# A change to a kernel

A Trainium2 kernel in raw Bass. Each change is traced through the code before it is run; then its result is given, and at the end why.

## The kernel

This version passes the check below. Parts that the changes do not touch are left out, as marked.

~~~python
import struct
from contextlib import ExitStack
import concourse.bass as bass
from concourse import mybir
F32 = mybir.dt.float32
BF16 = mybir.dt.bfloat16
U16 = mybir.dt.uint16
U32 = mybir.dt.uint32
I32 = mybir.dt.int32
ALU = mybir.AluOpType
ACT = mybir.ActivationFunctionType
AX = mybir.AxisListType
P = 128
B, C, H, W = 4, 128, 32, 32
N = H * W
TILES = B * N // P
HEADS, HD = 8, 16
# ... lines 18 to 22 left out
class Stage(ExitStack):
    def __init__(self, nc):
        super().__init__()
        self.nc, self.sems = nc, []
# ... lines 27 to 31 left out
        for sem in self.sems:
# ... lines 33 to 35 left out
class Chain:
    def __init__(self, eng, sem, base=0):
        self.eng, self.sem, self.base, self.n = eng, sem, base, 0
    def __call__(self, ins):
        self.n += 1
        ins.then_inc(self.sem, 1)
        self.eng.wait_ge(self.sem, self.base + self.n)
# ... lines 43 to 51 left out
class Machine:
    def __init__(self, nc, ctx, ins):
        self.nc, self.ctx, self.ins = nc, ctx, ins
        self.xc = self.sb("x_channels", [P, B, N], F32)
        self.tt = self.xc[:].rearrange("p b (t c) -> p (b t) c", c=C)
        self.xnT = self.sb("normalised_channels", [P, B, N], F32)
        self.ident = self.sb("ident", [P, P], F32)
        self.identb = self.sb("identb", [P, P], BF16)
        self.sums_out, self.sums_in, self.inverse_out, self.inverse_in, self.gathered = (
            nc.alloc_semaphore(x) for x in ("sums_out", "sums_in", "inverse_out", "inverse_in", "gathered"))
        self.rounds = 0
        self.scattered, self.fetched = nc.alloc_semaphore("scattered"), [nc.alloc_semaphore(f"fetched{i}") for i in range(8)]
    def sb(self, name, shape, dt, ctx=None):
        return (ctx or self.ctx).enter_context(self.nc.sbuf_tensor(name, shape, dt))
    def psum(self, name, shape, ctx):
        return ctx.enter_context(self.nc.psum_tensor(f"{name}_bank", shape, F32))
    def sem(self, name, ctx):
        return ctx.semaphore(name)
def make_identities(m):
    nc = m.nc
    with Stage(nc) as ctx:
        zeroed, made, loaded = (m.sem(f"i_{x}", ctx) for x in ("zeroed", "made", "loaded"))
# ... lines 74 to 79 left out
        def _(pool):
# ... lines 81 to 83 left out
            for one in (m.ident, m.identb):
                pool.affine_select(out=one[:], in_=one[:], compare_op=ALU.not_equal, fill=1.0, base=0,
                                   pattern=[[-1, P]], channel_multiplier=1).then_inc(made, 1)
            pool.wait_ge(made, 2)
def group_norm(m, name, out_of, eps=1e-5):
    nc = m.nc
    with Stage(nc) as ctx:
        sb = lambda n, s, dt=F32: m.sb(f"{name}_{n}", s, dt, ctx)
# ... lines 92 to 94 left out
        loaded, ready, summed, rooted, dve_step = (m.sem(f"{name}_{x}", ctx) for x in ("loaded", "ready", "summed", "rooted", "dve"))
# ... lines 96 to 132 left out
def token_norm(m, name, keep=None, collected=None, eps=1e-5):
    nc = m.nc
    G = 4
    GROUPS = TILES // G
    with Stage(nc) as ctx:
        sb = lambda n, s, dt=F32: m.sb(f"{name}_{n}", s, dt, ctx)
# ... lines 139 to 143 left out
        added, spread, ready, rooted, normed, turned, taken, dve_step = (
            m.sem(f"{name}_{x}", ctx) for x in ("added", "spread", "ready", "rooted", "normed", "turned", "taken", "dve"))
        block = ctx.enter_context(nc.Block())
        @block.gpsimd
        def _(pool):
            if collected is not None:
                picks, routed = collected
                for t in range(TILES):
                    for i, slots in enumerate(picks.slots):
                        pool.indirect_dma_start(out=got[:, t, i, :], out_offset=None, in_=routed.y,
                                                in_offset=bass.IndirectOffsetOnAxis(ap=slots[:, t:t + 1], axis=0)).then_inc(m.fetched[t // G], 16)
        @block.vector
        def _(dve):
            step = Chain(dve, dve_step)
            step(dve.memset(epsb[:], eps))
            def add_experts(g):
                dve.wait_ge(m.fetched[g], 2 * G * 16)
                for i in range(2):
                    if i == 1:
                        dve.wait_ge(added, (2 * g + 1) * G)
                    for t in range(g * G, (g + 1) * G):
                        dve.scalar_tensor_tensor(out=m.tt[:, t, :], in0=got[:, t, i, :], scalar=collected[0].weight[:, t, i:i + 1], in1=m.tt[:, t, :],
                                                 op0=ALU.mult, op1=ALU.add).then_inc(added, 1)
                dve.wait_ge(added, (2 * g + 2) * G)
            for g in range(GROUPS + 1):
# ... lines 169 to 178 left out
                if g >= 1:
# ... lines 180 to 183 left out
                    for t in range(before.start, before.stop):
                        dve.tensor_scalar(xn[:, t, :], m.tt[:, t, :], mv[:, t, 0:1], rstd[:, t:t + 1], ALU.subtract, ALU.mult).then_inc(normed, 1)
        @block.scalar
        def _(act):
            for g in range(GROUPS + 1):
# ... lines 189 to 191 left out
                if g >= 1:
                    act.wait_ge(turned, g)
                    act.activation(m.xnT[:].rearrange("p b n -> p (b n)")[:, (g - 1) * G * P:g * G * P], ps[(g - 1) % 2][:], ACT.Copy).then_inc(taken, 1)
            act.wait_ge(taken, GROUPS)
        @block.tensor
        def _(pe):
            for g in range(GROUPS):
                if g >= 2:
                    pe.wait_ge(taken, g - 1)
                pe.wait_ge(normed, G * (g + 1))
# ... lines 202 to 208 stand in the diff
        sb = lambda n, s, dt=F32: m.sb(f"{name}_{n}", s, dt, ctx)
        w = sb("w", [P, 3, C])
        bqk, bvb = sb("bqk", [P, 2]), sb("bvb", [P, C])
        xs, q, k, v = sb("xs", [P, N]), sb("q", [P, N]), sb("k", [P, N]), sb("v", [P, T, C])
        neg, rows, inv = sb("neg", [P, T]), sb("rows", [P, T]), sb("inv", [P, T])
        prob, probT = [sb(f"prob{i}", [P, N]) for i in range(2)], [sb(f"probT{i}", [P, T, P]) for i in range(2)]
        out = [sb(f"out{i}", [P, C]) for i in range(2)]
        tril = sb("tril", [P, P]) if causal else None
        s_ps = [m.psum(f"{name}_s{i}", [P, N], ctx) for i in range(2)]
        t_ps = m.psum(f"{name}_t", [P, T, P], ctx)
        o_ps = m.psum(f"{name}_o", [P, 512], ctx)
        r_ps = m.psum(f"{name}_r", [P, 512], ctx)
        names = ("loaded", "staged", "qk_made", "v_made", "qk_kept", "v_kept", "scored", "maxed", "exped", "masked", "turned", "turn_kept",
                 "mixed", "inverted", "scaled", "out_turned", "added", "dve", "held")
# ... lines 223 to 228 stand in the diff
        def _(sp):
            for i, x in enumerate((wq, wk, wv)):
                sp.dma_start(w[:, i, :], x).then_inc(S["loaded"], 16)
            if not causal:
                sp.dma_start(bqk[:, 0:1], bq.rearrange("(c o) -> c o", o=1)).then_inc(S["loaded"], 16)
                sp.dma_start(bqk[:, 1:2], bk.rearrange("(c o) -> c o", o=1)).then_inc(S["loaded"], 16)
                sp.dma_start(bvb[:], bv.rearrange("(o c) -> o c", o=1).broadcast_to((P, C))).then_inc(S["loaded"], 16)
# ... lines 236 to 251 stand in the diff
            def project(b, i):
                pe.wait_ge(S["staged"], b + 1)
                if not isinstance(b, int) or b > 0:
                    pe.wait_ge(S["exped"], b * T - 1 + i)
                    if causal:
                        pe.wait_ge(S["masked"], b * T - 1 + i)
# ... lines 258 to 266 left out
            def attend(b, further):
                pe.wait_ge(S["qk_kept"], 2 * b + 2)
                def scores(t):
                    if t >= 2:
                        pe.wait_ge(S["exped"], b * T + t - 1)
                        if causal:
                            pe.wait_ge(S["masked"], b * T + t - 1)
# ... lines 274 to 281 left out
                def mix(t):
                    pe.wait_ge(S["turn_kept"], b * T + t + 1)
                    if t >= 1:
                        pe.wait_ge(S["added" if causal else "scaled"], b * T + t)
# ... lines 286 to 292 left out
                for t in range(T):
                    pe.wait_ge(S["masked" if causal else "exped"], b * T + t + 1)
# ... lines 295 to 298 left out
                    last.then_inc(S["turned"], 1)
# ... lines 300 to 317 left out
        def _(act):
            act.wait_ge(S["loaded"], 16 * (4 if causal else 6))
            def scale_out(b, t):
# ... lines 321 to 324 left out
                act.activation(out[t % 2][:], o_ps[:, 0:C], ACT.Copy, scale=inv[:, t:t + 1]).then_inc(S["scaled"], 1)
            def keep_turned(b, t):
                act.wait_ge(S["turned"], b * T + t + 1)
# ... lines 328 to 337 left out
            def attend(b, further):
                def exponentials(t):
                    act.wait_ge(S["maxed"], b * T + t + 1)
                    if t >= 2:
                        act.wait_ge(S["turned"], b * T + t - 1)
                    if causal:
                        act.activation(prob[t % 2][:, 0:width(t)], s_ps[t % 2][:, 0:width(t)], ACT.Exp, bias=neg[:, t:t + 1], scale=scale).then_inc(S["exped"], 1)
                    else:
                        act.activation(prob[t % 2][:], s_ps[t % 2][:], ACT.Exp, bias=neg[:, t:t + 1], accum_out=rows[:, t:t + 1]).then_inc(S["exped"], 1)
# ... lines 347 to 359 left out
            with act.Fori(0, B - 1) as b:
                attend(b, True)
            attend(B - 1, False)
        @block.vector
        def _(dve):
            dve.wait_ge(S["loaded"], 16 * (4 if causal else 6))
            def add_turned(b, t):
                dve.wait_ge(S["out_turned"], b * T + t + 1)
# ... lines 368 to 374 stand in the diff
                    dve.tensor_copy(v[:], t_ps[:]).then_inc(S["v_kept"], 1)
                else:
                    dve.tensor_tensor(v[:], t_ps[:], bvb[:].rearrange("p (o c) -> p o c", o=1).broadcast_to((P, T, C)), ALU.add).then_inc(S["v_kept"], 1)
                def maximum(t):
                    dve.wait_ge(S["scored"], b * T + t + 1)
                    if causal:
                        step(dve.tensor_reduce(neg[:, t:t + 1], s_ps[t % 2][:], AX.X, ALU.max))
                        dve.tensor_scalar(neg[:, t:t + 1], neg[:, t:t + 1], -scale, None, ALU.mult).then_inc(S["maxed"], 1)
                    else:
                        dve.tensor_reduce(neg[:, t:t + 1], s_ps[t % 2][:], AX.X, ALU.max, negate=True).then_inc(S["maxed"], 1)
                def add_output(t):
                    dve.wait_ge(S["mixed"], b * T + t + 1)
                    tile = at(m.xc, b)[:, t * C:(t + 1) * C]
                    dve.scalar_tensor_tensor(out=tile, in0=o_ps[:, 0:C], scalar=inv[:, t:t + 1], in1=tile, op0=ALU.mult,
                                             op1=ALU.add).then_inc(S["added"], 1)
                def mask(t):
                    dve.wait_ge(S["exped"], b * T + t + 1)
                    pr, n = prob[t % 2], width(t)
                    step(dve.tensor_tensor(pr[:, n - P:n], pr[:, n - P:n], tril[:], ALU.mult))
                    dve.scalar_tensor_tensor(out=pr[:, 0:n], in0=s_ps[t % 2][:, 0:n], scalar=0.0, in1=pr[:, 0:n], op0=ALU.not_equal,
                                             op1=ALU.mult, accum_out=rows[:, t:t + 1]).then_inc(S["masked"], 1)
                def invert(t):
                    if causal:
                        dve.wait_ge(S["masked"], b * T + t + 1)
                        step(dve.tensor_scalar(inv[:, t:t + 1], rows[:, t:t + 1], 1e-9, None, ALU.add))
# ... lines 400 to 405 stand in the diff
                    mask(0)
                for t in range(T):
                    if causal and t + 1 < T:
                        mask(t + 1)
                    if not causal:
                        dve.wait_ge(S["turned"], b * T + t + 1)
                        if t >= 2:
                            dve.wait_ge(S["mixed"], b * T + t - 1)
# ... lines 414 to 419 stand in the diff
                    elif t >= 2:
                        add_turned(b, t - 2)
# ... lines 422 to 427 stand in the diff
    G = 4
    with Stage(nc) as ctx:
        ps = [m.psum(f"{name}_ps{i}", [P, G * P], ctx) for i in range(4)]
        turned, taken, stored = (m.sem(f"{name}_{x}", ctx) for x in ("turned", "taken", "stored"))
        block = ctx.enter_context(nc.Block())
# ... lines 433 to 435 left out
        def _(pe):
            for g in range(GROUPS):
# ... lines 438 to 441 left out
                last.then_inc(turned, 1)
        @block.vector
        def _(dve):
            for g in range(GROUPS):
                dve.wait_ge(turned, g + 1)
                dve.tensor_copy(flat_x[:, g * G * P:(g + 1) * G * P], ps[g % 4][:]).then_inc(taken, 1)
        if out is not None:
            @block.sync
            def _(sp):
                for b in range(B):
                    sp.wait_ge(taken, (b + 1) * GROUPS // B)
                    sp.dma_start(out[b].rearrange("c h w -> c (h w)"), m.xc[:, b, :]).then_inc(stored, 16)
                sp.wait_ge(stored, B * 16)
class HeadScratch:
    def __init__(self, nc, name, n):
        self.together = n <= 256
        shape = [3, P, B, n] if self.together else [B, 3, P, n]
        self.q, self.k = (nc.dram_tensor(f"{name}_{x}_parts", shape, BF16, kind="Internal").ap() for x in "qk")
        self.v = nc.dram_tensor(f"{name}_v", [B, min(P, n), n // min(P, n), HEADS * SLOT], F32, kind="Internal").ap()
# ... lines 461 to 467 left out
def many_heads_attention(m, name, n, scratch, out, scale, bias_parts=None, ahead=None):
    nc = m.nc
    TN, CH = min(P, n), min(512, n)
    T, NH, NC = n // TN, n // CH, n // CH
# ... lines 472 to 485 left out
    with Stage(nc) as ctx:
        sb = lambda nm, s, dt=F32: m.sb(f"{name}_{nm}", s, dt, ctx)
# ... lines 488 to 496 left out
            sums_dram = nc.dram_tensor(f"{name}_sums_d", [4, n], F32, kind="Internal").ap()
            inverse_dram = nc.dram_tensor(f"{name}_inverse_d", [4, n], F32, kind="Internal").ap()
# ... lines 499 to 506 left out
        scored, exped, mixed, kept, dve_step = (m.sem(f"{name}_{x}", ctx) for x in ("scored", "exped", "mixed", "kept", "dve"))
# ... lines 508 to 544 left out
        def _(sp):
            def load_qk(b, s, loaded):
                for parts, dram, slots in ((qs, scratch.q, Q_PART), (ks, scratch.k, K_PART)):
                    for slot, level in enumerate(slots):
                        rows = slice(slot * HD, (slot + 1) * HD)
# ... lines 550 to 565 left out
            def rows(b, c):
# ... lines 567 to 606 left out
        def _(pe):
# ... lines 608 to 616 left out
            def emit(b, slots):
# ... lines 618 to 660 left out
                for k in range(slots):
# ... lines 662 to 669 left out
                    turned, at_ = behind(b, k, 1)
# ... lines 671 to 720 left out
        def _(dve):
            def emit(b, slots):
# ... lines 723 to 758 left out
                def divide_chunk(of, c):
                    s, h = c // NH, c % NH
                    hold(dve, kept, of * CPB + c + 1, held_dve)
                    part, sums = out[:, s, of, h * CH:(h + 1) * CH], wide[1][:, 0:CH]
# ... lines 763 to 769 left out
                for k in range(slots):
# ... lines 771 to 773 left out
                    turned, place = behind(b, k, 1)
# ... lines 775 to 791 left out
class ScaleWeights:
    def __init__(self, m, ctx, i, ins):
        self.wqk, self.wv = m.sb(f"scale{i}_wqk", [P, 2, C], F32, ctx), m.sb(f"scale{i}_wv", [P, C], F32, ctx)
        self.bqk, self.bv = m.sb(f"scale{i}_bqk", [P, 2], F32, ctx), m.sb(f"scale{i}_bv", [P, C], F32, ctx)
        self.diag = m.sb(f"scale{i}_diag", [P, 9, P], F32, ctx)
        self.loaded = m.sem(f"scale{i}_loaded", ctx)
        self.w, self.b = ins["L1_conv_pw_w"][i], ins["L1_conv_pw_b"][i]
# ... lines 799 to 805 left out
def conv_head_inputs(m, name, sizes, scratch, padded, taps, ins):
# ... lines 807 to 810 left out
    with Stage(nc) as ctx:
        sb = lambda nm, s, dt=F32: m.sb(f"{name}_{nm}", s, dt, ctx)
# ... lines 813 to 821 left out
        diag_made, tapped, src_kept, qk_made, v_made, qk_kept, v_kept, begun, pos_added, cast, left, split, ones, pooled, pool_step = (
            m.sem(f"{name}_{z}", ctx) for z in ("diag_made", "tapped", "src_kept", "qk_made", "v_made", "qk_kept", "v_kept", "begun", "pos_added",
                                                "cast", "left", "split", "ones", "pooled", "pool_step"))
        stored = [m.sem(f"{name}_stored{i}", ctx) for i in range(2)]
# ... lines 826 to 844 left out
        def image(t, r):
            i = ROUNDS[r][0]
            rows = sizes[i] if i == 0 else B * (sizes[i] + 2) - 2
# ... lines 848 to 1023 left out
def head_inputs(m, name, scratch, wq, wk, wv, bq, bk, bv, k_scale):
    nc = m.nc
    n, T, CH = N, N // P, 512
    NC = n // CH
    with Stage(nc) as ctx:
        sb = lambda nm, s, dt=F32: m.sb(f"{name}_{nm}", s, dt, ctx)
# ... lines 1030 to 1035 left out
        ones, loaded, staged, qk_made, v_made, qk_kept, taken, cast, left, split, stored = (
            m.sem(f"{name}_{z}", ctx) for z in ("ones", "loaded", "staged", "qk_made", "v_made", "qk_kept", "taken", "cast", "left", "split", "stored"))
# ... lines 1038 to 1055 left out
        def part(b, i, level):
# ... lines 1057 to 1116 left out
class Picks:
    def __init__(self, m, ctx, name, n_experts):
        self.one_hot = [m.sb(f"{name}_pick{i}", [P, TILES, n_experts], F32, ctx) for i in range(2)]
        self.weight = m.sb(f"{name}_weight", [P, TILES, 2], F32, ctx)
        self.slots = [m.sb(f"{name}_slots{i}", [P, TILES], U32, ctx) for i in range(2)]
def route(m, name, n_experts, gate, gate_bias, picks, combine=None, combineT=None):
    nc = m.nc
    E = n_experts
    with Stage(nc) as ctx:
        sb = lambda nm, s, dt=F32: m.sb(f"{name}_{nm}", s, dt, ctx)
        gw, gb, logits, iota = sb("gw", [P, E]), sb("gb", [P, E]), sb("logits", [P, TILES, E]), sb("iota", [P, E])
        top, index, indexf = sb("top", [P, TILES, 8]), sb("index", [P, TILES, 8], U32), sb("indexf", [P, TILES, 2])
# ... lines 1129 to 1131 left out
        loaded, made, counted, compared, exped, combined, turned, taken, dve_step = (
            m.sem(f"{name}_{x}", ctx) for x in ("loaded", "made", "counted", "compared", "exped", "combined", "turned", "taken", "dve"))
# ... lines 1134 to 1144 left out
        def _(pe):
# ... lines 1146 to 1149 left out
            if combineT is not None:
                pe.wait_ge(combined, 1)
                for g in range(TILES // 4):
# ... lines 1153 to 1156 left out
                    last.then_inc(turned, 1)
# ... lines 1158 to 1162 left out
        def _(dve):
# ... lines 1164 to 1185 left out
            if combine is not None:
                for i, to in enumerate(picks.one_hot):
                    step(dve.tensor_tensor(to[:], to[:], weight[:, :, i:i + 1].broadcast_to((P, TILES, E)), ALU.mult))
                dve.tensor_tensor(combine[:], picks.one_hot[0][:], picks.one_hot[1][:], ALU.add).then_inc(combined, 1)
            if combineT is not None:
                for g in range(TILES // 4):
                    dve.wait_ge(turned, g + 1)
                    dve.tensor_copy(combineT[:, g, :], dT_ps[g % 2][0:E, :]).then_inc(taken, 1)
                dve.wait_ge(taken, TILES // 4)
ROUTED_TILES = 2 * TILES + 16
STEP_TILES = 40
class Routed:
    def __init__(self, m, ctx):
        rows = (ROUTED_TILES + STEP_TILES) * P
        self.x = m.nc.dram_tensor("routed_x", [rows, C], F32, kind="Internal").ap()
        self.y = m.nc.dram_tensor("routed_y", [ROUTED_TILES * P, C], F32, kind="Internal").ap()
        self.tile_expert = m.sb("tile_expert", [1, ROUTED_TILES], I32, ctx)
def clear_routed(sp, pool, routed, zeros, zeroed, cleared):
    if pool is not None:
        pool.memset(zeros[:], 0.0).then_inc(zeroed, 1)
    if sp is not None:
        sp.wait_ge(zeroed, 1)
        rows = routed.x.rearrange("(k p r) c -> k p (r c)", p=P, r=STEP_TILES)
# ... lines 1209 to 1285 stand in the diff
        step(dve.tensor_copy(bias[:], b_ps[0:HEADS, :]))
# ... lines 1287 to 1300 stand in the diff
        self.w12, self.w3 = m.sb("expert_w12", [P, n_experts, 2 * hidden], F32, ctx), m.sb("expert_w3", [P, n_experts, self.chunks, C], F32, ctx)
        self.dram = w1, w2, w3
    def load(self, sp, loaded):
        w1, w2, w3 = self.dram
        sp.dma_start(self.w12[:, :, 0:self.hidden], w1.rearrange("e c h -> c e h")).then_inc(loaded, 16)
        sp.dma_start(self.w12[:, :, self.hidden:], w2.rearrange("e c h -> c e h")).then_inc(loaded, 16)
        sp.dma_start(self.w3[:], w3.rearrange("e (k h) c -> h e k c", k=self.chunks)).then_inc(loaded, 16)
def dispatch_tokens(m, name, picks, routed, xn, weights, beside):
# ... lines 1309 to 1315 stand in the diff
        both, total, scan = sb("both", [P, TILES, E]), sb("total", [P, TILES, E]), [sb(f"scan{i}", [P, TILES, E]) for i in range(2)]
        count, tiles_i, tiles, ends = sb("count", [P, E]), sb("tiles_i", [P, E], I32), sb("tiles", [P, E]), [sb(f"ends{i}", [P, E]) for i in range(2)]
        slotf = sb("slotf", [P, 2, TILES])
        numbers, past, expert = sb("numbers", [1, ROUTED_TILES]), sb("past", [1, ROUTED_TILES, E]), sb("expert", [1, ROUTED_TILES])
        within_ps, total_ps = m.psum(f"{name}_within", [P, TILES, E], ctx), m.psum(f"{name}_total", [P, TILES, E], ctx)
        loaded, ready, counted, numbered, placed, dve_step = (m.sem(f"{name}_{x}", ctx) for x in ("loaded", "ready", "counted", "numbered", "placed", "dve"))
        block = ctx.enter_context(nc.Block())
        @block.sync
        def _(sp):
            sp.dma_start(before[:], m.ins["c_before"]).then_inc(loaded, 16)
# ... lines 1326 to 1331 left out
        def _(pe):
            pe.wait_ge(loaded, 16)
            pe.wait_ge(ready, 2)
            pe.matmul(within_ps[:].rearrange("p t e -> p (t e)"), before[:], both[:].rearrange("p t e -> p (t e)"), start=True, stop=True)
            pe.matmul(total_ps[:].rearrange("p t e -> p (t e)"), ones[:], both[:].rearrange("p t e -> p (t e)"), start=True, stop=True).then_inc(counted, 1)
            beside_tensor(pe)
# ... lines 1338 to 1348 stand in the diff
            pool.wait_ge(m.scattered, 16 * 2 * TILES)
        @block.vector
        def _(dve):
            step = Chain(dve, dve_step)
            dve.tensor_tensor(both[:], picks.one_hot[0][:], picks.one_hot[1][:], ALU.add).then_inc(ready, 1)
            dve.memset(ones[:], 1.0).then_inc(ready, 1)
# ... lines 1355 to 1364 left out
            base, slot = scan[now], scan[1 - now]
# ... lines 1366 to 1392 left out
def routed_experts(m, name, n_experts, weights, routed):
    nc = m.nc
    E, hidden, HC, ST, CHUNK = n_experts, weights.hidden, weights.chunks, STEP_TILES, 5
    w12, w3s = weights.w12, weights.w3
    CHUNKS, STEPS = ST // CHUNK, ROUTED_TILES // ST
    with Stage(nc) as ctx:
        sb = lambda nm, s, dt=F32: m.sb(f"{name}_{nm}", s, dt, ctx)
# ... lines 1400 to 1403 left out
        x_in, y_out = [m.sem(f"{name}_x_in{q}", ctx) for q in range(CHUNKS)], [m.sem(f"{name}_y_out{q}", ctx) for q in range(CHUNKS)]
        x_turned, x_kept, opened, gated, made, turned, kept, mixed, y_kept = (
            m.sem(f"{name}_{x}", ctx) for x in ("x_turned", "x_kept", "opened", "gated", "made", "turned", "kept_", "mixed", "y_kept"))
# ... lines 1407 to 1410 left out
        def _(sp):
            for q in range(CHUNKS):
                sp.dma_start(xs[:, q * CHUNK:(q + 1) * CHUNK, :], x_tiles[:, q * CHUNK:(q + 1) * CHUNK, :]).then_inc(x_in[q], 16)
# ... lines 1414 to 1506 left out
def gelu_experts(m, name, n_experts, w1, b1, w2, b2, combine, combineT, xn):
    nc = m.nc
    E, TG = n_experts, 4
    GROUPS = TILES // TG
    with Stage(nc) as ctx:
        sb = lambda nm, s, dt=F32: m.sb(f"{name}_{nm}", s, dt, ctx)
# ... lines 1513 to 1517 left out
        loaded, staged, opened, made, mixed, biased, bias_added, added = (
            m.sem(f"{name}_{x}", ctx) for x in ("loaded", "staged", "opened", "made", "mixed", "biased", "bias_added", "added"))
# ... lines 1520 to 1585 left out
class Ahead:
    def __init__(self, plain, padded):
        self.plain, self.padded = plain, padded
        self.loads = len(plain) + 8 * len(padded)
    def clear(self, pool, zeroed):
        for to, _ in self.padded:
            pool.memset(to[:], 0.0).then_inc(zeroed, 1)
    def load(self, sp, zeroed, loaded):
        for to, dram in self.plain:
            sp.dma_start(to, dram).then_inc(loaded, 16)
        sp.wait_ge(zeroed, len(self.padded))
        for to, rows in self.padded:
# ... lines 1598 to 1604 left out
    T = N // P
    with Stage(nc) as ctx:
        sb = lambda nm, s, dt=F32: m.sb(f"{name}_{nm}", s, dt, ctx)
# ... lines 1608 to 1643 left out
def fuse_scales(m, name, outs, wp, up2, up4, fb):
    nc = m.nc
    with Stage(nc) as ctx:
        sb = lambda nm, s, dt=F32: m.sb(f"{name}_{nm}", s, dt, ctx)
        s2, s4, f = sb("s2", [P, 2, 256]), sb("s4", [P, 2, 64]), sb("f", [P, 3, C])
        f_ps, ps = m.psum(f"{name}_f", [P, 4, C], ctx), m.psum(f"{name}_ps", [P, N], ctx)
        staged, projected, kept, fused, added = (m.sem(f"{name}_{x}", ctx) for x in ("staged", "projected", "kept_", "fused", "added"))
        block = ctx.enter_context(nc.Block())
        @block.tensor
        def _(pe):
            with pe.Fori(0, B) as b:
# ... lines 1655 to 1665 left out
                pe.wait_ge(kept, 2 * b + 2)
# ... lines 1667 to 1673 left out
        def _(dve):
            dve.sem_inc(added, 1)
            def fuse_batch(b, further):
                dve.wait_ge(projected, b + 1)
                dve.tensor_copy(f[:, 0:2, :], f_ps[:, 0:2, :]).then_inc(kept, 1)
                dve.tensor_copy(f[0:64, 2, :], f_ps[0:64, 2, :]).then_inc(kept, 1)
# ... lines 1680 to 1683 left out
                dve.scalar_tensor_tensor(out=batch, in0=ps[:], scalar=fb[:, 0:1], in1=batch, op0=ALU.add, op1=ALU.add).then_inc(added, 1)
            def stage_coarse(b):
                for to, src in ((s2, outs[1]), (s4, outs[2])):
                    dve.tensor_copy(to[:], src[:, :, bass.ds(b, 1), :].rearrange("p h o n -> p (h o) n")).then_inc(staged, 1)
# ... lines 1688 to 1691 left out
def scaled_attention_block(m, ins):
    nc = m.nc
    sizes = (H, H // 2, H // 4)
    with ExitStack() as outer:
        scratch = [HeadScratch(nc, f"scale{i}", s * s) for i, s in enumerate(sizes)]
        with Stage(nc) as ctx:
# ... lines 1698 to 1701 left out
            with nc.Block() as block:
                @block.sync
                def _(sp):
                    for i in range(3):
                        for j, kind in enumerate(("dw", "pos")):
                            sp.dma_start(taps[i][:, j, 0:9], ins[f"L1_conv_{kind}_w"][i].rearrange("c o y x -> c (o y x)")).then_inc(tap_loaded, 16)
                            sp.dma_start(taps[i][:, j, 9:10], ins[f"L1_conv_{kind}_b"][i].rearrange("(c o) -> c o", o=1)).then_inc(tap_loaded, 16)
# ... lines 1709 to 1718 left out
        for i, s in enumerate(sizes):
            if i == 2:
                wp = [m.sb(f"fuse_w{i}", [P, 2, C], F32, outer) for i in range(3)]
                up2, up4, fb = m.sb("up2", [P, 2, N], F32, outer), m.sb("up4", [64, N], F32, outer), m.sb("fb", [P, 1], F32, outer)
                fusion_w = ins["L1_conv_fusion_w"]
                ahead = Ahead([(up2[:], ins["c_up2"].rearrange("(k p) n -> p k n", p=P)), (up4[:], ins["c_up4"]),
                               (fb[:], ins["L1_conv_fusion_b"].rearrange("(c o) -> c o", o=1))],
                              [(wp[j], fusion_w[j * C:(j + 1) * C, :]) for j in range(3)])
            many_heads_attention(m, f"heads{i}", s * s, scratch[i], outs[i], HD ** -0.5, ahead=ahead if i == 2 else None)
        fuse_scales(m, "fuse", outs, wp, up2, up4, fb)
def hybrid_kernel(nc, ins, out):
# ... lines 1730 to 1737 stand in the diff
        with ExitStack() as layer:
            routed = Routed(m, layer)
            one_head_attention(m, "attn2", ins["L2_attn_WQ"], ins["L2_attn_WK"], ins["L2_attn_WV"], None, None, None, C ** -0.5, True, routed)
# ... lines 1741 to 1747 stand in the diff
                route(m, "route2", 16, ins["L2_ffn_gate_w"], ins["L2_ffn_gate_b"], picks)
                dispatch_tokens(m, "dispatch", picks, routed, xn, weights, beside)
            routed_experts(m, "experts2", 16, weights, routed)
            token_norm(m, "ln4", collected=(picks, routed))
        with ExitStack() as layer:
            heads_out = m.sb("heads_out", [P, 2, B, N], F32, layer)
            scratch = HeadScratch(nc, "edge", N)
            head_inputs(m, "in3", scratch, *(ins[f"L3_attn_{x}"] for x in ("Wq", "Wk", "Wv", "bq", "bk", "bv")), k_scale=HD ** -0.5)
# ... lines 1756 to 1773 left out
def kernel(**inputs):
# ... lines 1775 to 1788 left out
    ins = {}
    for name in arrays:
        arrays[name] = np.ascontiguousarray(arrays[name])
        ins[name] = nc.dram_tensor(name, arrays[name].shape, mybir.dt.from_np(arrays[name].dtype), kind="ExternalInput").ap()
# ... lines 1793 to 1795 left out
~~~

## The check

Each version is built for the chip and then run in the instruction-level simulator with its race detector on. The run must end, and the outputs must be finite and agree with the reference within bounds. A version can fail by a data race, a semaphore race, a deadlock, NaN or inf, wrong values, a read of memory that it has not written, or a refusal by the build. The simulator fills memory that was never written with NaN and refuses most reads of bytes that still belong to an earlier tile.

## Change 1, to the kernel above

~~~diff
--- before.py
+++ after.py
@@ -202,7 +202,7 @@
                 for t in range(G):
                     last = pe.transpose(ps[g % 2][:, t * P:(t + 1) * P], xn[:, g * G + t, :], m.ident[:])
                 last.then_inc(turned, 1)
-def one_head_attention(m, name, wq, wk, wv, bq, bk, bv, scale, causal, routed=None):
+def one_head_attention(m, name, wq, wk, wv, bq, bk, bv, scale, causal, routed=None, search=None):
     nc = m.nc
     T = N // P
     with Stage(nc) as ctx:
@@ -223,6 +223,8 @@
         S = {x: m.sem(f"{name}_{x}", ctx) for x in names}
         zeros = sb("zeros", [P, STEP_TILES * C]) if routed else None
         zeroed, cleared = m.sem(f"{name}_zeroed", ctx), m.sem(f"{name}_cleared", ctx)
+        if search:
+            search.place(ctx)
         block = ctx.enter_context(nc.Block())
         width = lambda t: (t + 1) * P if causal else N
         @block.sync
@@ -236,16 +238,22 @@
             else:
                 sp.dma_start(tril[:], m.ins["c_tril"]).then_inc(S["loaded"], 16)
             sp.wait_ge(S["loaded"], 16 * (4 if causal else 6))
+            if search:
+                search.sync(sp)
             if routed:
                 clear_routed(sp, None, routed, zeros, zeroed, cleared)
         @block.gpsimd
         def _(pool):
+            if search:
+                search.prepare(pool)
             if routed:
                 clear_routed(None, pool, routed, zeros, zeroed, cleared)
             pool.tensor_copy(xs[:], m.xnT[:, 0, :]).then_inc(S["staged"], 1)
             with pool.Fori(0, B - 1) as b:
                 hold(pool, S["v_made"], b + 1, S["held"])
                 pool.tensor_copy(xs[:], at(m.xnT, b + 1)).then_inc(S["staged"], 1)
+            if search:
+                search.gather(pool)
         @block.tensor
         def _(pe):
             pe.wait_ge(S["loaded"], 16 * (4 if causal else 6))
@@ -368,7 +376,7 @@
                 tile = at(m.xc, b)[:, t * P:(t + 1) * P]
                 dve.tensor_tensor(tile, r_ps[:, 0:P], tile, ALU.add).then_inc(S["added"], 1)
             PER = T * 4 if causal else 0
-            with dve.Fori(0, B) as b:
+            for b in range(B):
                 step = Chain(dve, S["dve"], b * PER)
                 dve.wait_ge(S["v_made"], b + 1)
                 if causal:
@@ -400,6 +408,8 @@
                         step(dve.reciprocal(inv[:, t:t + 1], inv[:, t:t + 1]))
                     else:
                         dve.reciprocal(inv[:, t:t + 1], rows[:, t:t + 1]).then_inc(S["inverted"], 1)
+                if search and b == 0:
+                    search.pack(dve)
                 maximum(0)
                 maximum(1)
                 if causal:
@@ -414,6 +424,8 @@
                         dve.tensor_copy(probT[t % 2][:], t_ps[:]).then_inc(S["turn_kept"], 1)
                     if t + 2 < T:
                         maximum(t + 2)
+                    if search and t % 2 == 1:
+                        search.search(dve, b * T // 2 + t // 2)
                     invert(t)
                     if causal:
                         add_output(t)
@@ -422,6 +434,8 @@
                 if not causal:
                     for t in range(T - 2, T):
                         add_turned(b, t)
+                if search and b == B - 1:
+                    search.choose(dve)
                 assert step.n == PER, step.n
 def turn_activations(m, name, out=None):
     nc = m.nc
@@ -1209,77 +1223,98 @@
         for k in range(rows.shape[0]):
             sp.dma_start(rows[k], zeros[:]).then_inc(cleared, 16)
         sp.wait_ge(cleared, 16 * rows.shape[0])
-def edge_bias(m, name, ctx, targets, attributes, we, be, bias_parts):
-    nc = m.nc
-    EDGES = targets.shape[0]
-    CHUNK, KEYS = 8192, N // P
-    CHUNKS = EDGES // CHUNK
+class EdgeSearch:
+    CHUNK, KEYS = 2048, N // P
+    def __init__(self, m, ctx, targets, attributes):
+        self.m, self.targets, self.attributes = m, targets, attributes
+        self.edges = targets.shape[0]
+        self.chunks = self.edges // self.CHUNK
+        K = self.KEYS
+        self.rows = m.sb("edges_rows", [P, K, 4], F32, ctx)
+        self.found = m.sb("edges_found", [P, K], F32, ctx)
+        self.dram = m.nc.dram_tensor("edges_targets", [self.edges], U16, kind="Internal").ap()
+    def place(self, ctx):
+        m, E, K = self.m, self.edges, self.KEYS
+        sb = lambda nm, s, dt=F32: m.sb(f"edges_{nm}", s, dt, ctx)
+        self.raw, self.a, self.c, self.short = sb("raw", [P, E // P], I32), sb("a", [P, E // P]), sb("c", [P, E // P]), sb("short", [P, E // P], U16)
+        self.text = [sb(f"text{i}", [P, self.CHUNK + K], U16) for i in range(2)]
+        self.keys, self.where = sb("keys", [P, K], I32), sb("where", [P, self.chunks, K], U32)
+        self.spot, self.miss, self.best, self.index = sb("spot", [P, self.chunks, K]), sb("miss", [P, self.chunks, K]), sb("best", [P, K]), sb("index", [P, K], U32)
+        self.loaded, self.packed, self.sent, self.keyed, self.keys_set, self.searched, self.indexed, self.ones, self.dve_step = (
+            m.sem(f"edges_{x}", ctx) for x in ("loaded", "packed", "sent", "keyed", "keys_set", "searched", "indexed", "ones", "dve"))
+        self.chunk_in = [m.sem(f"edges_chunk_in{i}", ctx) for i in range(2)]
+    def sync(self, sp):
+        sp.dma_start(self.raw[:], self.targets.rearrange("(p e) -> p e", p=P)).then_inc(self.loaded, 16)
+        sp.wait_ge(self.packed, 1)
+        sp.dma_start(self.dram.rearrange("(p e) -> p e", p=P), self.short[:]).then_inc(self.sent, 16)
+        sp.wait_ge(self.sent, 16)
+        for i in range(self.chunks):
+            if i >= 2:
+                sp.wait_ge(self.searched, i - 1)
+            part = self.dram[i * self.CHUNK:(i + 1) * self.CHUNK].rearrange("(o e) -> o e", o=1).broadcast_to((P, self.CHUNK))
+            sp.dma_start(self.text[i % 2][:, 0:self.CHUNK], part).then_inc(self.chunk_in[i % 2], 16)
+        for i in range(2):
+            sp.wait_ge(self.chunk_in[i], 16 * self.chunks // 2)
+    def prepare(self, pool):
+        pool.memset(self.rows[:, :, 3:4], 1.0).then_inc(self.ones, 1)
+        pool.iota(self.keys[:], pattern=[[P, self.KEYS]], base=0, channel_multiplier=1).then_inc(self.keyed, 1)
+    def gather(self, pool):
+        pool.wait_ge(self.indexed, 1)
+        for r in range(self.KEYS):
+            pool.indirect_dma_start(out=self.rows[:, r, 0:3], out_offset=None, in_=self.attributes,
+                                    in_offset=bass.IndirectOffsetOnAxis(ap=self.index[:, r:r + 1], axis=0)).then_inc(self.m.gathered, 16)
+        pool.wait_ge(self.m.gathered, 16 * self.KEYS)
+        pool.wait_ge(self.ones, 1)
+    def pack(self, dve):
+        step = Chain(dve, self.dve_step)
+        dve.wait_ge(self.loaded, 16)
+        a, c = self.a, self.c
+        step(dve.tensor_copy(a[:], self.raw[:]))
+        step(dve.tensor_scalar(c[:], a[:], 0.0, float(N), ALU.is_lt, ALU.mult))
+        step(dve.tensor_tensor(a[:], a[:], c[:], ALU.add))
+        step(dve.tensor_scalar(c[:], a[:], 0.0, float(2 * N), ALU.is_lt, ALU.mult))
+        step(dve.tensor_scalar(a[:], a[:], 0.0, float(N), ALU.max, ALU.min))
+        step(dve.tensor_tensor(a[:], a[:], c[:], ALU.max))
+        dve.tensor_copy(self.short[:], a[:]).then_inc(self.packed, 1)
+        dve.wait_ge(self.keyed, 1)
+        for i in range(2):
+            dve.tensor_copy(self.text[i][:, self.CHUNK:], self.keys[:]).then_inc(self.keys_set, 1)
+        self.steps = step.n
+    def search(self, dve, i):
+        if i == 0:
+            dve.wait_ge(self.keys_set, 2)
+        dve.wait_ge(self.chunk_in[i % 2], 16 * (i // 2 + 1))
+        text = self.text[i % 2]
+        dve.max_index(self.where[:, i, :], text[:, self.CHUNK:], text[:]).then_inc(self.searched, 1)
+    def choose(self, dve):
+        step = Chain(dve, self.dve_step, self.steps)
+        dve.wait_ge(self.searched, self.chunks)
+        step(dve.tensor_copy(self.spot[:], self.where[:]))
+        step(dve.tensor_scalar(self.miss[:], self.spot[:], float(self.CHUNK), float(2 * self.edges), ALU.is_ge, ALU.mult))
+        for i in range(self.chunks):
+            last = dve.scalar_tensor_tensor(out=self.spot[:, i, :], in0=self.spot[:, i, :], scalar=float(i * self.CHUNK), in1=self.miss[:, i, :], op0=ALU.add, op1=ALU.add)
+        step(last)
+        step(dve.tensor_reduce(self.best[:], self.spot[:].rearrange("p c k -> p k c"), AX.X, ALU.min))
+        step(dve.tensor_scalar(self.found[:], self.best[:], float(self.edges), None, ALU.is_lt))
+        step(dve.tensor_scalar(self.best[:], self.best[:], float(self.edges - 1), None, ALU.min))
+        dve.tensor_copy(self.index[:], self.best[:]).then_inc(self.indexed, 1)
+def edge_bias(m, name, ctx, search, we, be, bias_parts):
+    K = EdgeSearch.KEYS
     sb = lambda nm, s, dt=F32: m.sb(f"{name}_{nm}", s, dt, ctx)
-    raw, a, c_, short = sb("raw", [P, EDGES // P], I32), sb("a", [P, EDGES // P]), sb("c", [P, EDGES // P]), sb("short", [P, EDGES // P], U16)
-    text = [sb(f"text{i}", [P, CHUNK + KEYS], U16) for i in range(2)]
-    keys, where = sb("keys", [P, KEYS], I32), sb("where", [P, CHUNKS, KEYS], U32)
-    place, miss, best, found, index = sb("place", [P, CHUNKS, KEYS]), sb("miss", [P, CHUNKS, KEYS]), sb("best", [P, KEYS]), sb("found", [P, KEYS]), sb("index", [P, KEYS], U32)
-    rows, rowsT, wb = sb("rows", [P, KEYS, 4]), sb("rowsT", [4, N]), sb("wb", [4, HEADS])
+    rows, rowsT, wb = search.rows, sb("rowsT", [4, N]), sb("wb", [4, HEADS])
     bias, rest, parts = sb("bias", [HEADS, N]), sb("rest", [HEADS, N]), sb("parts", [HEADS, 3, N], BF16)
     ps, b_ps = m.psum(f"{name}_ps", [P, N], ctx), m.psum(f"{name}_b", [P, N], ctx)
-    dram = nc.dram_tensor(f"{name}_targets", [EDGES], U16, kind="Internal").ap()
-    loaded, packed, sent, keyed, keys_set, chunk_in, searched, indexed, ones, masked, turned, kept, summed, split, stored, dve_step = (
-        m.sem(f"{name}_{x}", ctx) for x in ("loaded", "packed", "sent", "keyed", "keys_set", "chunk_in", "searched", "indexed",
-                                            "ones", "masked", "turned", "kept_", "summed", "split", "stored", "dve"))
+    weighted, masked, turned, kept, summed, split, stored, dve_step = (
+        m.sem(f"{name}_{x}", ctx) for x in ("weighted", "masked", "turned", "kept_", "summed", "split", "stored", "bias_dve"))
     def sync(sp):
-        sp.dma_start(raw[:], targets.rearrange("(p e) -> p e", p=P)).then_inc(loaded, 16)
-        sp.dma_start(wb[0:3, :], we).then_inc(loaded, 16)
-        sp.dma_start(wb[3:4, :], be.rearrange("(o h) -> o h", o=1)).then_inc(loaded, 16)
-        sp.wait_ge(packed, 1)
-        sp.dma_start(dram.rearrange("(p e) -> p e", p=P), short[:]).then_inc(sent, 16)
-        sp.wait_ge(sent, 16)
-        for i in range(CHUNKS):
-            if i >= 2:
-                sp.wait_ge(searched, i - 1)
-            sp.dma_start(text[i % 2][:, 0:CHUNK], dram[i * CHUNK:(i + 1) * CHUNK].rearrange("(o e) -> o e", o=1).broadcast_to((P, CHUNK))).then_inc(chunk_in, 16)
-            sp.wait_ge(chunk_in, 16 * (i + 1))
+        sp.dma_start(wb[0:3, :], we).then_inc(weighted, 16)
+        sp.dma_start(wb[3:4, :], be.rearrange("(o h) -> o h", o=1)).then_inc(weighted, 16)
         sp.wait_ge(split, 1)
         sp.dma_start(bias_parts.rearrange("l h n -> h l n"), parts[:]).then_inc(stored, 16)
         sp.wait_ge(stored, 16)
-    def prepare(pool):
-        pool.memset(rows[:, :, 3:4], 1.0).then_inc(ones, 1)
-        pool.iota(keys[:], pattern=[[P, KEYS]], base=0, channel_multiplier=1).then_inc(keyed, 1)
-    def gpsimd(pool):
-        pool.wait_ge(indexed, 1)
-        for r in range(KEYS):
-            pool.indirect_dma_start(out=rows[:, r, 0:3], out_offset=None, in_=attributes,
-                                    in_offset=bass.IndirectOffsetOnAxis(ap=index[:, r:r + 1], axis=0)).then_inc(m.gathered, 16)
-        pool.wait_ge(m.gathered, 16 * KEYS)
     def vector(dve):
         step = Chain(dve, dve_step)
-        dve.wait_ge(loaded, 48)
-        step(dve.tensor_copy(a[:], raw[:]))
-        step(dve.tensor_scalar(c_[:], a[:], 0.0, float(N), ALU.is_lt, ALU.mult))
-        step(dve.tensor_tensor(a[:], a[:], c_[:], ALU.add))
-        step(dve.tensor_scalar(c_[:], a[:], 0.0, float(2 * N), ALU.is_lt, ALU.mult))
-        step(dve.tensor_scalar(a[:], a[:], 0.0, float(N), ALU.max, ALU.min))
-        step(dve.tensor_tensor(a[:], a[:], c_[:], ALU.max))
-        dve.tensor_copy(short[:], a[:]).then_inc(packed, 1)
-        dve.wait_ge(keyed, 1)
-        for i in range(2):
-            dve.tensor_copy(text[i][:, CHUNK:CHUNK + KEYS], keys[:]).then_inc(keys_set, 1)
-        dve.wait_ge(keys_set, 2)
-        for i in range(CHUNKS):
-            dve.wait_ge(chunk_in, 16 * (i + 1))
-            dve.max_index(where[:, i, :], text[i % 2][:, CHUNK:CHUNK + KEYS], text[i % 2][:]).then_inc(searched, 1)
-        dve.wait_ge(searched, CHUNKS)
-        step(dve.tensor_copy(place[:], where[:]))
-        step(dve.tensor_scalar(miss[:], place[:], float(CHUNK), float(2 * EDGES), ALU.is_ge, ALU.mult))
-        for i in range(CHUNKS):
-            last = dve.scalar_tensor_tensor(out=place[:, i, :], in0=place[:, i, :], scalar=float(i * CHUNK), in1=miss[:, i, :], op0=ALU.add, op1=ALU.add)
-        step(last)
-        step(dve.tensor_reduce(best[:], place[:].rearrange("p c k -> p k c"), AX.X, ALU.min))
-        step(dve.tensor_scalar(found[:], best[:], float(EDGES), None, ALU.is_lt))
-        step(dve.tensor_scalar(best[:], best[:], float(EDGES - 1), None, ALU.min))
-        dve.tensor_copy(index[:], best[:]).then_inc(indexed, 1)
-        dve.wait_ge(m.gathered, 16 * KEYS)
-        dve.wait_ge(ones, 1)
-        dve.tensor_tensor(rows[:], rows[:], found[:].rearrange("p (k o) -> p k o", o=1).broadcast_to((P, KEYS, 4)), ALU.mult).then_inc(masked, 1)
+        dve.tensor_tensor(rows[:], rows[:], search.found[:].rearrange("p (k o) -> p k o", o=1).broadcast_to((P, K, 4)), ALU.mult).then_inc(masked, 1)
         dve.wait_ge(turned, 1)
         dve.tensor_copy(rowsT[:], ps[0:4, :]).then_inc(kept, 1)
         dve.wait_ge(summed, 1)
@@ -1287,14 +1322,15 @@
         split_in_three(dve, step, parts[:], bias[:], rest[:]).then_inc(split, 1)
     def tensor(pe):
         pe.wait_ge(masked, 1)
-        for r in range(KEYS):
+        for r in range(K):
             last = pe.transpose(ps[0:4, r * P:(r + 1) * P], rows[:, r, :], m.ident[:])
         last.then_inc(turned, 1)
         pe.wait_ge(kept, 1)
+        pe.wait_ge(weighted, 32)
         for h in range(2):
             last = pe.matmul(b_ps[0:HEADS, h * 512:(h + 1) * 512], wb[:], rowsT[:, h * 512:(h + 1) * 512], start=True, stop=True)
         last.then_inc(summed, 1)
-    return sync, prepare, gpsimd, vector, tensor
+    return sync, vector, tensor
 class ExpertWeights:
     def __init__(self, m, ctx, n_experts, hidden, w1, w2, w3):
         self.hidden, self.chunks = hidden, hidden // P
@@ -1309,7 +1345,7 @@
     nc = m.nc
     E = picks.one_hot[0].shape[2]
     with Stage(nc) as ctx:
-        beside_sync, beside_prepare, beside_gpsimd, beside_vector, beside_tensor = beside(ctx)
+        beside_sync, beside_vector, beside_tensor = beside(ctx)
         weights_loaded = m.sem(f"{name}_weights_loaded", ctx)
         sb = lambda nm, s, dt=F32: m.sb(f"{name}_{nm}", s, dt, ctx)
         before, ones = sb("before", [P, P]), sb("ones", [P, P])
@@ -1338,11 +1374,8 @@
         @block.gpsimd
         def _(pool):
             pool.iota(numbers[:], pattern=[[1, ROUTED_TILES]], base=0, channel_multiplier=0, allow_small_or_imprecise_dtypes=True).then_inc(numbered, 1)
-            beside_prepare(pool)
             pool.wait_ge(placed, 2)
             for t in range(TILES):
-                if t == 3 * TILES // 4:
-                    beside_gpsimd(pool)
                 for slots in picks.slots:
                     pool.indirect_dma_start(out=routed.x, out_offset=bass.IndirectOffsetOnAxis(ap=slots[:, t:t + 1], axis=0),
                                             in_=xn[:, t, :], in_offset=None).then_inc(m.scattered, 16)
@@ -1730,8 +1763,9 @@
     with ExitStack() as ctx:
         m = Machine(nc, ctx, ins)
         make_identities(m)
+        search = EdgeSearch(m, ctx, ins["targets"], ins["attributes"])
         group_norm(m, "gn0", lambda b: (m.xc[:, b, :], m.xnT[:, b, :]))
-        one_head_attention(m, "attn0", *(ins[f"L0_conv_{x}"] for x in ("Wq", "Wk", "Wv", "bq", "bk", "bv")), 1.0, False)
+        one_head_attention(m, "attn0", *(ins[f"L0_conv_{x}"] for x in ("Wq", "Wk", "Wv", "bq", "bk", "bv")), 1.0, False, search=search)
         scaled_attention_block(m, ins)
         turn_activations(m, "to_tokens")
         token_norm(m, "ln2")
@@ -1741,7 +1775,7 @@
             picks = Picks(m, layer, "pick", 16)
             weights = ExpertWeights(m, layer, 16, 2 * C, ins["L2_ffn_w1"], ins["L2_ffn_w2"], ins["L2_ffn_w3"])
             bias_parts = nc.dram_tensor("bias_parts", [3, HEADS, N], BF16, kind="Internal").ap()
-            beside = lambda ctx: edge_bias(m, "edges", ctx, ins["targets"], ins["attributes"], ins["L3_attn_We"], ins["L3_attn_be"], bias_parts)
+            beside = lambda ctx: edge_bias(m, "edges", ctx, search, ins["L3_attn_We"], ins["L3_attn_be"], bias_parts)
             with ExitStack() as inputs:
                 xn = m.sb("xn3", [P, TILES, C], F32, inputs)
                 token_norm(m, "ln3", keep=xn)
~~~

### Trace

1. Hunks in order.
- `one_head_attention` gains `search=None`.
- `search.place(ctx)` allocates buffers and semaphores in the attention stage.
- SP gains `search.sync(sp)`. Pool gains `prepare` at its start and `gather` at its end.
- The DVE loop `with dve.Fori(0, B) as b` becomes `for b in range(B)`, for both attention calls.
- DVE gains `pack` at b = 0, `search` at odd t, and `choose` at b = 3.
- `EdgeSearch` takes the search out of `edge_bias`: CHUNK goes from 8192 to 2048, with `chunk_in` split in two. `rows` and `found` become persistent.
- `edge_bias` keeps masking, transposes, matmuls and the split, with a new `weighted` semaphore and three fewer returned functions.
- Dispatch drops `beside_prepare` and `beside_gpsimd`. `hybrid_kernel` builds the object and passes it.

2. The unrolled DVE loop. The waits `b * T + t + 1` become constants: b = 0, t = 0 gives 1, b = 1 gives 9, and b = 3, t = 7 gives 32. These are the numbers the register form gave. The nested functions are redefined on each trip and called in that trip, so the captured `b` is current. In the causal call, `Chain(dve, S["dve"], b * PER)` with PER = 32 starts at 0, 32, 64, 96, and `assert step.n == PER` holds each trip's count. In the first attention PER is 0; does `pack` disturb `step.n`? It makes its own local `step` on `self.dve_step`, so the assert still sees 0. `at(m.xc, b)` now receives an int; the body of `at` is left out, so that point stays unseen.

3. Number of searches. The call is `search.search(dve, b * T // 2 + t // 2)` for t = 1, 3, 5, 7. Trip b = 0 gives 0, 1, 2, 3; b = 1 gives 4 to 7; b = 3 gives 12 to 15. That is 16 calls, which needs `chunks` = 16, so 32768 edges. The shape of `targets` is not printed. The old code requires only a whole number of 8192 chunks; 32768 would be four of them. The chosen CHUNK fits that size and no other, so this remains an assumption.

4. SP against DVE: can they block each other? SP loads `raw`, incrementing `loaded` to 16, then waits `packed` ≥ 1. DVE reaches `pack` after the b = 0 value projection, which needs PE and Pool's first `staged`. Pool's `prepare` waits on nothing and comes before that copy. DVE waits `loaded` 16 and `keyed` 1, both supplied without DVE. `packed` releases SP, which stores `short` and waits `sent` 16 before reading the DRAM copy; the completion wait is the ordering the Trainium skill requires for a DMA reading what an earlier DMA wrote. Chunks 0 and 1 go out at once. Chunk 2 waits `searched` ≥ 1, chunk 15 waits ≥ 14. Search i needs only chunk i, whose buffer needs only search i − 2. No cycle forms.

5. Chunk semaphores: can a wait be met by the wrong DMA? Old code shared `chunk_in` but waited per DMA; now two chunks may be in flight. They use different semaphores. On `chunk_in[0]`, chunk 2 is issued after search 0 completed, and search 0 itself waited for 16. Search 2 waits 32, search 14 waits 128. At most one DMA per semaphore is in flight, which is the skill's one-semaphore-per-slot rule for DMA. SP's last wait is 16 * 16 // 2 = 128 on each, equal to eight DMAs.

6. Text buffers. DMA writes columns 0:2048, while DVE writes 2048:2056 from `keys` twice. Search 0 waits `keys_set` 2, and chunk 0's arrival, so all 2056 columns are written before the first read; search 1 follows on the same engine. Chunk 2 overwrites text[0] only after search 0. `max_index` keeps its operand forms, an eight-wide match list and a u16 row, with a u32 output of eight. A missing key matches its own tail copy at 2048 or more, which the `is_ge` against `float(self.CHUNK)` catches.

7. `pack` and `choose` chains. `pack` steps six times, so `self.steps` = 6, and the final copy to `short` increments `packed` instead. `choose` starts a chain at base 6, so its first wait is 7, correct. It waits `searched` 16 before reading `where`. The sixteen additions touch disjoint slices of `spot`; only the last has its completion waited for. Could the reduction see an earlier slice stale? DVE is strict FIFO, and the others precede a completed instruction, so they are finished too. The values stay at or below 2048 + 8 + 30720 + 65536, exact in fp32. `found`, then the in-place clamp of `best`, are each stepped; `index` then raises `indexed`.

8. Gather. Pool's indirect DMAs wait `indexed` 1, read `index[:, r:r + 1]` and write `rows[:, r, 0:3]`. Column 3 comes from the memset, so the bytes are disjoint. Eight DMAs raise `m.gathered` to 128, which Pool waits for, and it waits `ones`. Is `m.gathered` at zero then? The old dispatch-time wait was also an absolute 128, so no earlier layer can be counting on it without breaking the old wait. Pool's staging loop precedes `gather`, so PE's `staged` waits never wait for the search's end.

9. The moved reads. `vector` no longer waits for `gathered` or `ones`; it reads `rows` and `search.found` at once. Their writers finished in the first attention's block: Pool waited for the DMAs and the memset there, and `found` is stepped on DVE. Both tensors live in the outer `ctx`, so their bytes are not reused. Stage exit lines are partly left out; the kernel relies on block ends elsewhere, as when `xnT` passes between stages without a semaphore.

10. `wb`. The old DVE wait `loaded` ≥ 48 covered it, through `masked`, for PE. Is PE still ordered after the two loads? `pe.wait_ge(weighted, 32)` stands before the matmuls, and two DMAs give exactly 32. Rows 0:3 and 3:4 are all written. The new chain in `vector` begins on a fresh `bias_dve` at base 0, as its constructor says.

11. Names and space. `edges_rows` and `edges_found` coexist with `edges_rowsT` and others; no duplicate appears. Methods `place`, `search` and `sync` are not shadowed by attributes, since `place` the tensor became `spot`. Persistent growth is 128 + 32 bytes per partition. In the attention, the addition is about 14 KiB next to roughly 35 KiB of stage buffers and 33 KiB persistent, far below the limit. PSUM there stays at 4 + 2 + 1 + 1 = 8 banks, untouched. Whether 160 bytes matter in the unseen conv stages cannot be formed.

12. Removed dispatch calls: Pool loses `prepare` and `gather`, and no remaining printed wait in `edge_bias` names `indexed`, `keyed` or `ones`. The destructuring takes three values, and `edge_bias` returns three. The calls of `beside_sync` and `beside_vector` are in left-out lines, with unchanged names.

13. Weighing. No printed line yields a fault. The riskiest access is the unguarded read of `rows` in `vector`, closed by `pool.wait_ge(self.m.gathered, 16 * self.KEYS)` in an earlier block. The residue is the edge count, the int passed to `at`, and unseen space totals. The forecast is that the version passes.

Verdict before the run: it passes the check (chance of passing: 84 in 100).

### Result

The version passed the check. It also gave the right result on a Trainium2 chip.

## Why change 1 passed

A near version failed with a semaphore race:

~~~text
SemaphoreRace: DVE (I-927) waits for semaphore $148 edges_chunk_in >= 16, which can be met by SP (I-166) (incremented it to 16) and also by SP (I-167) (incremented it to 32): on hardware the wait may pass after either.
~~~

From that version to this one:

~~~diff
--- before.py
+++ after.py
@@ -1241,6 +1241,7 @@
         self.keys, self.where = sb("keys", [P, K], I32), sb("where", [P, self.chunks, K], U32)
         self.spot, self.miss, self.best, self.index = sb("spot", [P, self.chunks, K]), sb("miss", [P, self.chunks, K]), sb("best", [P, K]), sb("index", [P, K], U32)
-        self.loaded, self.packed, self.sent, self.keyed, self.keys_set, self.chunk_in, self.searched, self.indexed, self.ones, self.dve_step = (
-            m.sem(f"edges_{x}", ctx) for x in ("loaded", "packed", "sent", "keyed", "keys_set", "chunk_in", "searched", "indexed", "ones", "dve"))
+        self.loaded, self.packed, self.sent, self.keyed, self.keys_set, self.searched, self.indexed, self.ones, self.dve_step = (
+            m.sem(f"edges_{x}", ctx) for x in ("loaded", "packed", "sent", "keyed", "keys_set", "searched", "indexed", "ones", "dve"))
+        self.chunk_in = [m.sem(f"edges_chunk_in{i}", ctx) for i in range(2)]
     def sync(self, sp):
         sp.dma_start(self.raw[:], self.targets.rearrange("(p e) -> p e", p=P)).then_inc(self.loaded, 16)
@@ -1251,8 +1252,8 @@
             if i >= 2:
                 sp.wait_ge(self.searched, i - 1)
-                sp.wait_ge(self.chunk_in, 16 * i)
             part = self.dram[i * self.CHUNK:(i + 1) * self.CHUNK].rearrange("(o e) -> o e", o=1).broadcast_to((P, self.CHUNK))
-            sp.dma_start(self.text[i % 2][:, 0:self.CHUNK], part).then_inc(self.chunk_in, 16)
-        sp.wait_ge(self.chunk_in, 16 * self.chunks)
+            sp.dma_start(self.text[i % 2][:, 0:self.CHUNK], part).then_inc(self.chunk_in[i % 2], 16)
+        for i in range(2):
+            sp.wait_ge(self.chunk_in[i], 16 * self.chunks // 2)
     def prepare(self, pool):
         pool.memset(self.rows[:, :, 3:4], 1.0).then_inc(self.ones, 1)
@@ -1283,5 +1284,5 @@
         if i == 0:
             dve.wait_ge(self.keys_set, 2)
-        dve.wait_ge(self.chunk_in, 16 * (i + 1))
+        dve.wait_ge(self.chunk_in[i % 2], 16 * (i // 2 + 1))
         text = self.text[i % 2]
         dve.max_index(self.where[:, i, :], text[:, self.CHUNK:], text[:]).then_inc(self.searched, 1)
~~~

The riskiest place is the pair of chunk loads that SP issues back to back. For i = 0 and 1 SP waits on no search, so both DMAs can be in flight before search 0.

In the near version both raised one `chunk_in`, and its `sp.wait_ge(self.chunk_in, 16 * i)` began only at i = 2. The message names the pair: DVE's wait for 16 could be met by I-166 or by I-167. The Trainium skill states the chip's reason: a DMA's 16 increments come from engines that finish independently, so two DMAs sharing a semaphore can fill the count before the first has landed. It asks for one semaphore per in-flight slot.

Here `then_inc(self.chunk_in[i % 2], 16)` and `dve.wait_ge(self.chunk_in[i % 2], 16 * (i // 2 + 1))` keep the two apart. Chunk 2 reuses `chunk_in[0]` only after `sp.wait_ge(self.searched, 1)`, and search 0 had already waited for 16. So each semaphore has one load in flight, up to 128 for chunks 14 and 15.

In the kernel before the change a shared `chunk_in` was safe because `sp.wait_ge(chunk_in, 16 * (i + 1))` followed every load.

The trace in hindsight. The forecast was right. Step 5 decided it: it asked whether the wrong DMA could meet the wait and closed that with the alternating semaphores and the `searched` wait. One count in step 1 is false: `edge_bias` returned five functions and now returns three, which is two fewer, not three (step 12 has the three right). Step 11's 14 KiB recounts to about 13 KiB. Neither touches the forecast.

Recounted: 32 at t = 7 of trip 3; 16 search calls; six stepped instructions in `pack`; 128 on each chunk semaphore; 160 persistent bytes; eight PSUM banks.

Step 3 guessed 32768 edges, since `targets` has no printed shape; the pass settles that guess. It also settles the int passed to `at` (step 2) and the space in the unseen stages (step 11). Steps 9 and 12 rested partly on left-out lines.

To carry over. When a change lets two DMA loads be in flight where each was awaited before the next, check that each slot has its own semaphore, or that every wait on a shared one counts both loads, and that a slot's next load is issued only after the consumer of its previous one.
